# Dense max pass: block products taken in pairs over three two-bank PSUM slots, with one vector op per pair

A Trainium2 kernel in raw Bass, reviewed for correctness before it was run.

## The reference

~~~python
import numpy as np
import jax
import jax.numpy as jnp
def _softmax(x, axis=-1):
    return jax.nn.softmax(x, axis=axis)
def _gelu(x):
    return jax.nn.gelu(x, approximate=True)
def _silu(x):
    return jax.nn.silu(x)
def _sigmoid(x):
    return jax.nn.sigmoid(x)
def _layernorm(x, axis=-1, eps=1e-05):
    m = jnp.mean(x, axis=axis, keepdims=True)
    v = jnp.var(x, axis=axis, keepdims=True)
    return (x - m) / jnp.sqrt(v + eps)
def _scatter_add(tgt, idx, src, axis=0):
    return tgt.at[idx].add(src)
def _segment_sum(src, seg, n):
    return jax.ops.segment_sum(src, seg, n)
kernel_name = 'mk_gnn_preln_d1_gnn_r8_3820fc'
def setup_inputs(seed: int=0):
    np.random.seed(seed)
    _w = jnp.asarray
    def _rec_inputs():
        import jax
        import jax.numpy as jnp
        _gk = jax.random.key(seed)
        x = -0.0005121 + 1.001 * jax.random.normal(jax.random.fold_in(_gk, 1), (6250, 64), jnp.float32)
        _s = jax.random.randint(jax.random.fold_in(_gk, 2), (100000,), 0, 6250, jnp.int32)
        _d = jax.random.randint(jax.random.fold_in(_gk, 3), (100000,), 0, 6250, jnp.int32)
        _loop = jnp.arange(6250, dtype=jnp.int32)
        src = jnp.concatenate([_s, _d, _loop])
        dst = jnp.concatenate([_d, _s, _loop])
        _o = jnp.argsort(dst, stable=True)
        src = src[_o]
        dst = dst[_o]
        edge_attr_4 = -0.0005303 + 1.00001 * jax.random.normal(jax.random.fold_in(_gk, 12), (206250, 4), jnp.float32)
        return (x, src, dst, edge_attr_4)
    x, src, dst, edge_attr_4 = _rec_inputs()
    def _L0_gnn_setup():
        import jax, jax.numpy as jnp
        import numpy as np
        import math
        N_NODES = 6250
        N_EDGES = 62500
        HIDDEN = 64
        N_LAYERS = 4
        DELTA = 2.5
        N_AGG = 6
        N_SCALE = 3
        EPS_BN = 1e-05
        def _batchnorm(x, gamma, beta):
            mu = jnp.mean(x, axis=0)
            var = jnp.mean(jnp.square(x - mu), axis=0)
            return (x - mu) * jax.lax.rsqrt(var + EPS_BN) * gamma + beta
        def _pna_layer(h, src, dst, WM, bM, WU, bU, g_t, b_t, Wmix, bmix, g_o, b_o):
            n = h.shape[0]
            msg = jnp.concatenate([h[src], h[dst]], axis=1) @ WM + bM
            deg = jax.ops.segment_sum(jnp.ones(src.shape[0], h.dtype), dst, num_segments=n)
            denom = jnp.maximum(deg, 1.0)[:, None]
            s = jax.ops.segment_sum(msg, dst, num_segments=n)
            mean = s / denom
            mean_sq = jax.ops.segment_sum(msg * msg, dst, num_segments=n) / denom
            var = jax.nn.relu(mean_sq - mean * mean)
            std = jnp.sqrt(var + 1e-30)
            has = (deg > 0)[:, None]
            mx = jnp.where(has, jax.ops.segment_max(msg, dst, num_segments=n), 0.0)
            mn = jnp.where(has, jax.ops.segment_min(msg, dst, num_segments=n), 0.0)
            agg = jnp.concatenate([mean, mx, mn, std, var, s], axis=1)
            logD = jnp.log(deg + 1.0)[:, None]
            amp = logD / DELTA
            att = jnp.where(logD > 0, DELTA / jnp.where(logD > 0, logD, 1.0), 0.0)
            h_neigh = jnp.concatenate([agg, agg * amp, agg * att], axis=1)
            hu = jnp.concatenate([h, h_neigh], axis=1) @ WU + bU
            hu = hu * (1.0 / math.sqrt(n))
            hbn = _batchnorm(hu, g_t, b_t)
            hm = jax.nn.leaky_relu(hbn @ Wmix + bmix, 0.01)
            out = hm + h
            return jax.nn.relu(_batchnorm(out, g_o, b_o)) + h
        key = jax.random.key(seed)
        ks = jax.random.split(key, 12)
        d = HIDDEN
        L = N_LAYERS
        din_u = (N_AGG * N_SCALE + 1) * d
        return {'node_feat': jax.random.normal(ks[0], (N_NODES, d), jnp.float32), 'edge_feat': jax.random.normal(ks[1], (N_EDGES, 4), jnp.float32), 'edge_src': jax.random.randint(ks[2], (N_EDGES,), 0, N_NODES, jnp.int32), 'edge_dst': jax.random.randint(ks[3], (N_EDGES,), 0, N_NODES, jnp.int32), 'WM': jax.random.normal(ks[4], (L, 2 * d, d), jnp.float32) / math.sqrt(2 * d), 'bM': jnp.zeros((L, d), jnp.float32), 'WU': jax.random.normal(ks[5], (L, din_u, d), jnp.float32) / math.sqrt(din_u), 'bU': jnp.zeros((L, d), jnp.float32), 'gamma_t': jnp.ones((L, d), jnp.float32), 'beta_t': jnp.zeros((L, d), jnp.float32), 'Wmix': jax.random.normal(ks[6], (L, d, d), jnp.float32) / math.sqrt(d), 'bmix': jnp.zeros((L, d), jnp.float32), 'gamma_o': jnp.ones((L, d), jnp.float32), 'beta_o': jnp.zeros((L, d), jnp.float32)}
    _L0_gnn_all = _L0_gnn_setup()
    _L0_gnn_in = {k: v for k, v in _L0_gnn_all.items() if k in ('WM', 'bM', 'WU', 'bU', 'gamma_t', 'beta_t', 'Wmix', 'bmix', 'gamma_o', 'beta_o')}
    del _L0_gnn_all
    return {'x': x, 'src': src, 'dst': dst, 'edge_attr_4': edge_attr_4, 'L0_gnn_WM': _L0_gnn_in['WM'], 'L0_gnn_bM': _L0_gnn_in['bM'], 'L0_gnn_WU': _L0_gnn_in['WU'], 'L0_gnn_bU': _L0_gnn_in['bU'], 'L0_gnn_gamma_t': _L0_gnn_in['gamma_t'], 'L0_gnn_beta_t': _L0_gnn_in['beta_t'], 'L0_gnn_Wmix': _L0_gnn_in['Wmix'], 'L0_gnn_bmix': _L0_gnn_in['bmix'], 'L0_gnn_gamma_o': _L0_gnn_in['gamma_o'], 'L0_gnn_beta_o': _L0_gnn_in['beta_o']}
def reference(x, src, dst, edge_attr_4, L0_gnn_WM, L0_gnn_bM, L0_gnn_WU, L0_gnn_bU, L0_gnn_gamma_t, L0_gnn_beta_t, L0_gnn_Wmix, L0_gnn_bmix, L0_gnn_gamma_o, L0_gnn_beta_o):
    import jax
    import jax.numpy as jnp
    def _L0_gnn_ref(node_feat, edge_feat, edge_src, edge_dst, WM, bM, WU, bU, gamma_t, beta_t, Wmix, bmix, gamma_o, beta_o):
        import jax, jax.numpy as jnp
        import numpy as np
        import math
        N_NODES = 6250
        N_EDGES = 62500
        HIDDEN = 64
        N_LAYERS = 4
        DELTA = 2.5
        N_AGG = 6
        N_SCALE = 3
        EPS_BN = 1e-05
        def _batchnorm(x, gamma, beta):
            mu = jnp.mean(x, axis=0)
            var = jnp.mean(jnp.square(x - mu), axis=0)
            return (x - mu) * jax.lax.rsqrt(var + EPS_BN) * gamma + beta
        def _pna_layer(h, src, dst, WM, bM, WU, bU, g_t, b_t, Wmix, bmix, g_o, b_o):
            n = h.shape[0]
            msg = jnp.concatenate([h[src], h[dst]], axis=1) @ WM + bM
            deg = jax.ops.segment_sum(jnp.ones(src.shape[0], h.dtype), dst, num_segments=n)
            denom = jnp.maximum(deg, 1.0)[:, None]
            s = jax.ops.segment_sum(msg, dst, num_segments=n)
            mean = s / denom
            mean_sq = jax.ops.segment_sum(msg * msg, dst, num_segments=n) / denom
            var = jax.nn.relu(mean_sq - mean * mean)
            std = jnp.sqrt(var + 1e-30)
            has = (deg > 0)[:, None]
            mx = jnp.where(has, jax.ops.segment_max(msg, dst, num_segments=n), 0.0)
            mn = jnp.where(has, jax.ops.segment_min(msg, dst, num_segments=n), 0.0)
            agg = jnp.concatenate([mean, mx, mn, std, var, s], axis=1)
            logD = jnp.log(deg + 1.0)[:, None]
            amp = logD / DELTA
            att = jnp.where(logD > 0, DELTA / jnp.where(logD > 0, logD, 1.0), 0.0)
            h_neigh = jnp.concatenate([agg, agg * amp, agg * att], axis=1)
            hu = jnp.concatenate([h, h_neigh], axis=1) @ WU + bU
            hu = hu * (1.0 / math.sqrt(n))
            hbn = _batchnorm(hu, g_t, b_t)
            hm = jax.nn.leaky_relu(hbn @ Wmix + bmix, 0.01)
            out = hm + h
            return jax.nn.relu(_batchnorm(out, g_o, b_o)) + h
        del edge_feat
        h = node_feat
        for i in range(N_LAYERS):
            h = _pna_layer(h, edge_src, edge_dst, WM[i], bM[i], WU[i], bU[i], gamma_t[i], beta_t[i], Wmix[i], bmix[i], gamma_o[i], beta_o[i])
        return h
    h = jnp.maximum(_layernorm(x, axis=-1), 0.0)
    x = x + _L0_gnn_ref(h, edge_attr_4, src, dst, L0_gnn_WM, L0_gnn_bM, L0_gnn_WU, L0_gnn_bU, L0_gnn_gamma_t, L0_gnn_beta_t, L0_gnn_Wmix, L0_gnn_bmix, L0_gnn_gamma_o, L0_gnn_beta_o)
    return x
_drawn_inputs = setup_inputs
def setup_inputs(seed=0):
    import zlib
    import numpy as np
    out = dict(_drawn_inputs(seed))
    spreads = {'L0_gnn_bM': (0.0, 0.453),
     'L0_gnn_bU': (0.0, 0.8),
     'L0_gnn_gamma_t': (1.0, 0.2),
     'L0_gnn_beta_t': (0.0, 0.362),
     'L0_gnn_bmix': (0.0, 0.317),
     'L0_gnn_gamma_o': (1.0, 0.2),
     'L0_gnn_beta_o': (0.0, 0.1)}
    factors = {}
    for name, (base, spread) in spreads.items():
        noise = np.random.default_rng([zlib.crc32(name.encode()), seed]).standard_normal(out[name].shape)
        drawn = base * np.exp(spread * noise) if base else spread * noise
        out[name] = jnp.asarray(drawn.astype(out[name].dtype))
    for name, factor in factors.items():
        out[name] = (out[name] * factor).astype(out[name].dtype)
    return out
~~~

## The kernel before

This version passed the check below.

Parts that the change does not touch are left out, as marked.

~~~python
import math
from contextlib import ExitStack
import concourse.bass as bass
from concourse import mybir
F32, I32, I16, BF16 = mybir.dt.float32, mybir.dt.int32, mybir.dt.int16, mybir.dt.bfloat16
ALU = mybir.AluOpType
ACT = mybir.ActivationFunctionType
AX = mybir.AxisListType
ds = bass.ds
P = 128
N = 6250
E = 206250
D = 64
LAYERS = 4
AGGS = 6
DELTA = 2.5
EPS = 1e-5
HUGE = 3.0e38
NP = 125
TILES = 50
HALF = 25
FC = HALF * NP
BATCH = 4
BATCHES = -(-HALF // BATCH)
WIDE = BATCH * NP
STEPS = [slice(m * WIDE, min((m + 1) * WIDE, FC)) for m in range(BATCHES)]
BLOCK = 550
BLOCKS = E // BLOCK
SEARCHES = TILES + 1
PICKED = [0, 6, 17, 34, SEARCHES]
FOUND_FIRST = 40
ROUND = 64
WIN_STEP, WIN = 16, ROUND + 16
WINDOWS = E // WIN_STEP + 1
WIN_DIRECT = (E - WIN) // WIN_STEP + 1
TAIL0 = WIN_DIRECT * WIN_STEP
TAIL_REAL = E - TAIL0
TAIL = (WINDOWS - WIN_DIRECT - 1) * WIN_STEP + WIN
LIST = TILES * ROUND
CH = 482
NCH = 13
QP = CH * NCH
BLOCK_W = 9 * D // 2
RING = 5
STREAM, GROUPS = 5, TILES // RING
BLOCK_BITS = -(1 << 23) + 0xFF80
GB = RING * CH
EBLK = 3
VROWS = TILES // 2
SEL = 64 + VROWS - 1
RT = TILES
TT = RT + 1
DUMMY = RT
ACCW = 4 * D
def planned():
# ... lines 56 to 73 left out
PLAN = planned()
ROUNDS = PLAN[0]
WIDTH = [sum(c > r for c in PLAN) for r in range(ROUNDS)]
FIRST = [sum(WIDTH[:r]) for r in range(ROUNDS + 1)]
STATIC = FIRST[ROUNDS]
GC, RING_G = 3, 5
BY_ROUND = [(r, t, min(GC, WIDTH[r] - t)) for r in range(ROUNDS) for t in range(0, WIDTH[r], GC)]
SPREAD = [(k + 0.5) / len(part) for part in ([g for g in BY_ROUND if g[2] > 1], [g for g in BY_ROUND if g[2] == 1])
          for k in range(len(part))]
COL_GROUPS = [g for _, g in sorted(zip(SPREAD, sorted(BY_ROUND, key=lambda g: g[2] == 1)))]
LEAD = [g for g in COL_GROUPS if g[1] >= HALF][:14]
COL_GROUPS = LEAD + [g for g in COL_GROUPS if g not in LEAD]
SLOT_COLS = [sum(w for _, _, w in COL_GROUPS[b::RING_G]) for b in range(RING_G)]
COL_SPANS = [(64, 584), (56, 574)]
REST = RT * ROUND
BINS = ROUND + 4
COUNTING = P
BIG_TILES = -(-(E // (ROUND + 1)) // P)
BIG_GROUP = 4
BT = BINS * TILES
SCAN_CHUNKS = 8
SCAN = BT // SCAN_CHUNKS
PAY = D + 4
W_BB, W_U0, W_MIX, W_BM, W_U, W_COL = 0, 128, 256, 384, 448, 1024
W_ALL = W_COL + 6
C_BMIX, C_GT, C_BT, C_GO, C_BO, C_BU = (W_COL + i for i in range(6))
PAIRS = [(1, 2), (0, 5), (3, 4)]
M_GROUPS = [(0, 4, 8), (4, 10, 24), (10, 16, 32), (16, 23, 40), (23, HALF, TILES)]
REST_LOADS = 6 + 6 + 12 + 1
# ... lines 103 to 107 left out
ORDER = [s for m in range(BATCHES) for s in blocks_of(m)]
BATCH_AT = [m for m in range(BATCHES) for _ in blocks_of(m)]
def build(nc, x, src, dst, WM, bM, WU, bU, gamma_t, beta_t, Wmix, bmix, gamma_o, beta_o, out):
    assert E == BLOCKS * BLOCK and BLOCKS <= 512 and N == NP * TILES
    assert BT == SCAN * SCAN_CHUNKS and SCAN <= 512 and QP >= N
    windows = nc.dram_tensor("windows", (WINDOWS, WIN), I32).ap()
    pos_d = nc.dram_tensor("pos_d", (RT * P, PAY), I32).ap()
    table = nc.dram_tensor("table", (N, 2 * D), F32).ap()
    left = nc.dram_tensor("left", (RT * P, ACCW), F32).ap()
    ohd = nc.dram_tensor("ohd", (NCH * GROUPS, NP + 1, GB), BF16).ap()
    vd = nc.dram_tensor("vd", (TILES, QP), BF16).ap()
    dense_d = nc.dram_tensor("dense_d", (2, P, QP), F32).ap()
# ... lines 120 to 123 left out
    with ExitStack() as ctx:
        def sb(name, shape, dt=F32):
            return ctx.enter_context(nc.sbuf_tensor(name, shape, dt))
        def sem(name):
            return ctx.enter_context(nc.semaphore(name))
        accL = sb("accL", [P, TT * ACCW])
        split = sb("split", [P, TILES, 3, 3 * D], BF16)
        RE = sb("RE", [P, (STREAM + 2) * GB // 2])
# ... lines 132 to 135 left out
        CNT = sb("CNT", [P, RT])
        W = sb("W", [P, W_ALL])
        WAB = sb("WAB", [P, LAYERS, P])
        ident = sb("ident", [P, P])
        fold = sb("fold", [P, P])
        HD = sb("HD", [P, TILES, 2])
        AA = sb("AA", [P, TILES, 2])
        RDEN = sb("RDEN", [P, TILES])
# ... lines 144 to 148 left out
        bins64 = sb("bins64", [P, ROUND])
        tops_of, first_of, extra_of, number_of = (sb(f"round_{n}", [1, ROUND], I32) for n in ("tops", "first", "extra", "number"))
        sums_u = sb("sums_u", [P, HALF])
        sqs_u = sb("sqs_u", [P, HALF])
        sums_o = sb("sums_o", [P, BATCHES])
        sqs_o = sb("sqs_o", [P, BATCHES])
        col = sb("col", [P, 22])
        extra = sb("extra", [1, 1], I32)
        turns = sb("turns", [1, 1], I32)
        bigbuf = sb("bigbuf", [P, 320])
        aggb = sb("aggb", [P, 1536])
        bank = [ctx.enter_context(nc.psum_tensor(f"bank{i}", [P, 512], F32)) for i in range(8)]
        G, SB = [bank[2 + i] for i in range(RING)], bank[7]
        TPS, APS, UPS, BPS = [bank[0], bank[1]], [bank[2], bank[3]], [bank[4], bank[5]], [bank[6], bank[7]]
        HPS = [UPS[k][:, 6 * D:6 * D + NP] for k in range(2)]
        (c_nmu, c_std, c_rstd, c_scale, c_bias, c_zb, c_sum, c_sq, c_about, c_off, c_slope, c_var, c_shift_u, c_shift_o,
         tiny, epsc, oneh, kb, answers, none, least, most) = (col[:, k:k + 1] for k in range(22))
        n_all, n_quart = float(FC), FC / 4
        back = RE[:, :].bitcast(BF16)
        BK = [back[:, b * GB:(b + 1) * GB] for b in range(STREAM)]
        VB = [back[:, b * GB:(b + 1) * GB] for b in range(STREAM, STREAM + 2)]
        accM = [scr[:, 0:CH], scr[:, CH:2 * CH]]
        stM = scr[:, 2 * CH:3 * CH]
        stS = scr[:, 3 * CH:4 * CH]
        HUT = scr[:, 0:FC]
        T = accL[:, 0:TILES * 2 * D].rearrange("p (a j f) -> p a j f", a=2, j=HALF)
        acc3 = accL[:, :].rearrange("p (t f) -> p t f", f=ACCW)
        OT = accL[:, 6500:6500 + FC]
        Z = accL[:, 9700:9700 + FC]
        spl = split[:, :, :, :].rearrange("p (a j) k w -> p a j k w", a=2)
        rest_r = aggb[:, 0:BATCH * 2 * P]
        ring = rows[:, 0:RING_G * GC, :]
        flat_split = split[:, :, :, :].rearrange("p s k w -> p (s k w)").bitcast(F32)
        MT, ST = (flat_split[:, k * BLOCK_W * HALF:k * BLOCK_W * HALF + 2 * FC] for k in range(2))
        Lv = accL[:, 0:TILES * ACCW].rearrange("p (a j f) -> p a j f", a=2, j=HALF)
# ... lines 184 to 187 left out
        SQ = flat_rows[:, 750:1006].rearrange("p (a f) -> p a f", a=2)
        mq = [flat_rows[:, 1006 + 256 * k:1262 + 256 * k].rearrange("p (a f) -> p a f", a=2) for k in range(2)]
        hu = [flat_rows[:, 1518 + 128 * k:1646 + 128 * k] for k in range(2)]
        BS = flat_rows[:, 1774:1902].rearrange("p (a f) -> p a f", a=2)
# ... lines 192 to 195 left out
        XF = flat_split[:, 0:LIST].rearrange("p (a j f) -> p a j f", a=2, j=HALF)
        OUTB = flat_split[:, LIST:2 * LIST].rearrange("p (a j f) -> p a j f", a=2, j=HALF)
# ... lines 198 to 211 left out
        LEN = small(TILES)
# ... lines 213 to 222 left out
        SELW = small((SEL + P + 1) // 2).bitcast(BF16)
# ... lines 224 to 243 left out
        WINB = accL[:, w0:w0 + TILES * WIN].rearrange("p (t w) -> p t w", w=WIN).bitcast(I32)
        KA, KB = accL[:, 0:LIST], accL[:, LIST:2 * LIST]
        tmpA, tmpB = accL[:, 2 * LIST:3 * LIST], accL[:, 3 * LIST:4 * LIST]
        XN = flat_split[:, 0:LIST].rearrange("p (t f) -> p t f", f=D)
# ... lines 248 to 250 left out
        KF = flat_split[:, 2 * LIST:3 * LIST]
        code = flat_split[:, 0:LIST // 2].bitcast(BF16)
        half_w = (FC + 1) // 2
        EB = [RE[:, k * half_w:(k + 1) * half_w].bitcast(BF16) for k in range(EBLK)]
        VI = flat_split[:, LIST:LIST + FC].bitcast(I32)
        scale_v = row_i[:, 0:1].bitcast(F32)
        codeT, V = (RE[:, k * half_w:(k + 1) * half_w].bitcast(BF16) for k in (EBLK, EBLK + 1))
        PAYB = accL[:, 9600:9600 + TILES * PAY].bitcast(I32).rearrange("p (t f) -> p t f", f=PAY)
# ... lines 259 to 268 left out
        big_idx = bigbuf[:, 296:296 + BIG_GROUP].bitcast(I32)
        names = (
            "ld_smp ld_x ld_wab tail_ld win_st dve_c pool_c v a passed "
            "smp_done smp_ps ndh_done c1_ps c1_done c2_done win_ready aligned "
            "h0_done h0_ps h0_ev "
            "codes codes_ps codes_ev hot_done ps1 ps1_used ps2 rank_done sc_pos pos_ld "
            "e_ready e_used v_ps v_int v_low v_ev vd_st cmp "
            "big_mx big_mx2 turns_done "
            "w_free w_rest a_ps t_ev tab_ready hi_done split_done cls tab_st blank cleared acc_ready "
            "g_ready g_used dense_done s_evac m_staged st_m st_s "
            "kb_done big_v big_ready big_next big_found big_rows big_added big_reset "
            "gathered listed own_done paid idx_ready summed added tops masked joined lf_sc "
            "t_ps t_used mq_ready sq_done x_ready agg_a agg_v at_ps at_ev u_ps hu_done ht_ps hut_ev fin_v shift "
            "row_sum sq_rows row_var fold_ps root aff1 ws_done zb_done mix_ps z_done leaky ot_done shift_o aff2 "
            "normed r_done h_next ld_xf fin_ps fin_ev fin_st").split()
        S = {n: sem(n) for n in names}
        blk_s = [sem(f"found{i}") for i in range(7)]
        col_g = blk_s[0:RING_G]
        SEARCHED = [16 * len(range(b, SEARCHES, 7)) for b in range(RING_G)]
# ... lines 288 to 297 left out
        def wait_at(eng, s, value):
            eng.wait_ge(S[s] if isinstance(s, str) else s, value)
        def chained(eng, name):
            n = [0]
# ... lines 302 to 307 left out
        BIG_STEPS = 17
        @block.sync
        def _(sp):
            with nc.allow_non_contiguous_dma(reason="one sample of each block"):
                sp.dma_start(samples_i[0:1, :], bass.AP(dst.tensor, 0, [[E, 1], [BLOCK, BLOCKS]])).then_inc(S["ld_smp"], 16)
            sp.wait_ge(S["dve_c"], 1)
            for a in range(2):
# ... lines 315 to 317 left out
            sp.dma_start(tail_i[0:1, 0:TAIL_REAL], src[TAIL0:E].rearrange("(p f) -> p f", p=1)).then_inc(S["tail_ld"], 16)
            sp.dma_start(windows[0:even, :], bass.AP(src.tensor, 0, [[WIN_STEP, even], [1, WIN]])).then_inc(S["win_st"], 16)
            sp.dma_start(windows[even:WIN_DIRECT, :],
                         bass.AP(src.tensor, even * WIN_STEP, [[WIN_STEP, WIN_DIRECT - even], [1, WIN]])).then_inc(S["win_st"], 16)
            sp.wait_ge(S["tail_ld"], 16)
            for i in range(WINDOWS - WIN_DIRECT):
# ... lines 324 to 337 left out
            def fetch_numbers(c, g, slot):
                if not isinstance(c, int) or c * GROUPS + g >= 2:
                    wait(sp, "cmp", c * GROUPS + g - 1)
                sp.dma_start(VB[slot][0:NP + 1, :].rearrange("p (k n) -> p k n", k=RING),
                             numbers[g:g + 1, :, ds(c * CH, CH)].to_broadcast([NP + 1, RING, CH])).then_inc(vb_ld[slot], 16)
            def fetch_after(c, g):
                if g + 2 < GROUPS:
# ... lines 345 to 357 left out
            def fetch(l, c, g, ahead):
                wait(sp, "dense_done", (l * NCH + c) * GROUPS + g + 2)
                sp.dma_start(BK[g % STREAM][0:NP + 1, :],
                             ohd[ds(ahead, 1), :, :].rearrange("o p n -> (o p) n")).then_inc(oh_ld[g % STREAM], 16)
# ... lines 362 to 405 left out
        def _(act):
# ... lines 407 to 417 left out
            for j in range(HALF):
                act.wait_ge(S["h0_ps"], j + 1)
                nc.scalar.copy(hT[:, j * NP:(j + 1) * NP], bank[2 + j % 2][:, 0:NP]).then_inc(S["h0_ev"], 1)
            act.wait_ge(S["h0_ev"], HALF)
            for m in range(BATCHES):
                act.sem_inc(S["h_next"])
            for m, r in enumerate(STEPS):
                act.wait_ge(S["codes_ps"], m + 1)
                nc.scalar.copy(codeT[:, r], bank[m % 2][:, 0:r.stop - r.start]).then_inc(S["codes_ev"], 1)
            act.wait_ge(S["v_ps"], 1)
            for m, r in enumerate(STEPS):
                nc.scalar.activation(VI[:, r], bank[m][:, 0:r.stop - r.start], ACT.Copy, scale=scale_v).then_inc(S["v_int"], 1)
            act.wait_ge(S["own_done"], 1)
            nc.scalar.copy(PAYB[:, :, 0:ROUND].rearrange("p t j -> p j t"),
# ... lines 432 to 435 left out
            with act.Fori(0, LAYERS) as l:
                def turned(m):
                    j0, n = batch_of(m)
                    wait(act, "a_ps", l * BATCHES + m + 1)
                    nc.scalar.copy(T[0:NP, :, j0:j0 + n, 0:D],
                                   G[m % RING][0:NP, 0:n * P].rearrange("p (j a f) -> p a j f", a=2, f=D)).then_inc(S["t_ev"], 1)
                def evacuate(c):
                    wait(act, "dense_done", (l * NCH + c + 1) * GROUPS + 1)
                    wait(act, "st_s", (l * NCH + c) * 16 + 16)
                    nc.scalar.copy(stS, SB[:, 0:CH]).then_inc(S["s_evac"], 1)
                def store_chunk(c):
                    wait(act, "s_evac", l * NCH + c + 2)
                    nc.scalar.dma_start(dense_d[1, :, ds(c * CH, CH)], stS).then_inc(S["st_s"], 16)
                    wait(act, "m_staged", l * NCH + c + 1)
                    nc.scalar.dma_start(dense_d[0, :, ds(c * CH, CH)], stM).then_inc(S["st_m"], 16)
                def table_part(m):
                    j0, n = batch_of(m)
# ... lines 453 to 496 left out
                def load_dense(g):
                    j0, j1, after = M_GROUPS[g]
                    chunks = NCH - 1 if j1 * 2 * NP <= (NCH - 1) * CH else NCH
                    wait(act, "dense_done", (l * NCH + NCH - 1) * GROUPS + -(-after // RING) + 1)
                    wait(act, "st_m", (l * NCH + chunks) * 16 + 16)
                    wait(act, "st_s", (l * NCH + chunks) * 16 + 16)
                    r = slice(j0 * 2 * NP, j1 * 2 * NP)
                    for k, v in enumerate((MT, ST)):
# ... lines 505 to 528 left out
                def evacuate_features(j):
                    for k in range(2):
# ... lines 531 to 533 left out
                        nc.scalar.copy(aggT[k], APS[k][:, 0:3 * NP]).then_inc(S["at_ev"], 1)
                def turn(j):
                    i = l * HALF + j
                    if j * NP < 2 * CH <= (j + 1) * NP:
                        wait(act, "st_m", (l + 1) * (16 * NCH) + 16)
                        wait(act, "st_s", (l + 1) * (16 * NCH) + 16)
                    wait(act, "ht_ps", i + 1)
                    nc.scalar.activation(HUT[:, j * NP:(j + 1) * NP], HPS[j % 2], ACT.Identity, bias=W[:, C_BU:C_BU + 1],
# ... lines 542 to 563 left out
                def root(n, scale2):
                    wait(act, "fold_ps", l * 5 + 3 * n + 2)
                    nc.scalar.activation(c_std, bank[7][:, 0:1], ACT.Sqrt, bias=epsc, scale=scale2 / N).then_inc(S["root"], 1)
                root(0, 1.0 / N)
                wait(act, "zb_done", l + 1)
                for m in range(BATCHES + 2):
                    if m < BATCHES:
                        r = STEPS[m]
                        wait(act, "mix_ps", l * BATCHES + m + 1)
                        nc.scalar.activation(Z[:, r], bank[m % 4][:, 0:r.stop - r.start], ACT.Identity, bias=c_zb).then_inc(S["z_done"], 1)
                    if m < 2:
                        continue
# ... lines 576 to 587 left out
        def _(pool):
# ... lines 589 to 620 left out
            with pool.Fori(0, LAYERS) as l:
# ... lines 622 to 633 left out
                NG = len(COL_GROUPS)
# ... lines 635 to 673 left out
        def _(dve):
# ... lines 675 to 742 left out
            nc.vector.memset(sqs_o[:, :], 0.0)
            nc.vector.nop().then_inc(S["big_added"], 1)
            nc.vector.nop().then_inc(S["gathered"], 16 * RT)
            nc.vector.nop().then_inc(S["idx_ready"], RT)
            nc.vector.nop().then_inc(S["added"], RT + 1)
            nc.vector.nop().then_inc(S["tops"], 1)
            nc.vector.nop().then_inc(S["joined"], RING_G)
            nc.vector.nop().then_inc(S["s_evac"], 1)
            nc.vector.nop().then_inc(S["w_free"], 1)
            nc.vector.nop().then_inc(S["g_used"], RING)
            nc.vector.nop().then_inc(S["dense_done"], 1)
            nc.vector.nop().then_inc(S["st_m"], 16)
            nc.vector.nop().then_inc(S["st_s"], 16)
            for b in range(STREAM):
                nc.vector.nop().then_inc(oh_ld[b], 16 * NCH * GROUPS // STREAM)
            def found_windows(i0, i1):
                r = slice(i0, i1)
                dve.wait_ge(S["c2_done"], min(i1 + 1, SEARCHES))
                step(nc.vector.scalar_tensor_tensor(rp[:, r], c1[:, r], float(BLOCK), c2[:, r], ALU.mult, ALU.add))
# ... lines 762 to 777 left out
            for k in range(4):
                nc.vector.tensor_scalar(offb[:, k, :], start_i[:, :], 8 >> k, None, ALU.bitwise_and)
            nc.vector.tensor_reduce(LT2[:, :], deg[:, :], AX.X, ALU.max).then_inc(S["big_mx"], 1)
            dve.wait_ge(S["ld_x"], 32)
            h03 = h0.rearrange("p (t f) -> p t f", f=D)
# ... lines 783 to 795 left out
            step(nc.vector.tensor_tensor(h03, h03, bcast(key.unsqueeze(2), b3), ALU.mult))
            nc.vector.tensor_scalar(h0, h0, 0.0, None, ALU.max).then_inc(S["h0_done"], 1)
            step(nc.vector.tensor_scalar(cnt[:, :], AA[:, :, 0], 0.5, None, ALU.max))
            nc.vector.tensor_scalar(AA[:, :, 0], AA[:, :, 0], 1.0 / DELTA, None, ALU.mult)
# ... lines 800 to 868 left out
            def of_block():
# ... lines 870 to 875 left out
                nc.vector.tensor_scalar(EB[k % EBLK][:, 0:2 * half_w], codeT[:, 0:2 * half_w], 2.0 ** (s - 61), 2.0 ** (s - 62),
                                        ALU.min, ALU.max).then_inc(S["e_ready"], 1)
                made[0] += 1
            stage = [0]
# ... lines 880 to 917 left out
            for k in range(SCAN_CHUNKS):
                dve.wait_ge(S["ps1"], k + 1)
                r = slice(k * SCAN, (k + 1) * SCAN)
                step(nc.vector.tensor_tensor_scan(before[:, r], onesf[:, 0:SCAN], bank[k][:, 0:SCAN],
                                                  before[:, k * SCAN - 1:k * SCAN] if k else 0.0, ALU.mult, ALU.add))
                nc.vector.nop().then_inc(S["ps1_used"], 1)
            upto = before.rearrange("p (c i) -> p i c", i=TILES)[0:1, TILES - 1, 1:ROUND + 1]
            step(nc.vector.tensor_scalar(tops_f[0:1, :], upto, 1.0 / P, 0.5 - 0.5 / P, ALU.mult, ALU.add))
# ... lines 926 to 947 left out
            dve.wait_ge(S["paid"], 1)
            nc.vector.nop().then_inc(S["t_ps"], 1)
            def further_rounds(l):
                nc.vector.memset(kb, float(ROUND)).then_inc(S["kb_done"], 1)
                wait(dve, "kb_done", (l * (more + 1)) + 1)
                with dve.Fori(0, more) as k:
                    with dve.Fori(0, BIG_TILES) as t:
# ... lines 955 to 970 left out
                        step(nc.vector.tensor_scalar(big_keep, big_past, -1.0, 1.0, ALU.mult, ALU.add))
                        nc.vector.nop().then_inc(S["big_ready"], 1)
                        dve.wait_ge(S["big_found"], 16)
                        cur, nxt, w = *big, WIN
# ... lines 975 to 1001 left out
            STEPS_ALL = 3 * BATCHES + 12 + 6 * HALF
# ... lines 1003 to 1008 left out
            def dense_part(l, numbers, chunks):
# ... lines 1010 to 1020 left out
                    step(ins)
                    for a in range(2):
                        ins = nc.vector.tensor_tensor(spl[0:NP, a, j0:j0 + n, 2, D:3 * D], r4[:, a],
                                                      spl[0:NP, a, j0:j0 + n, 1, D:3 * D], ALU.subtract)
                    step(ins)
                    for a in range(2):
                        ins = nc.vector.tensor_scalar(spl[0:NP, a, j0:j0 + n, :, 0:D], spl[0:NP, a, j0:j0 + n, :, D:2 * D],
                                                      -1.0, None, ALU.mult)
                    ins.then_inc(S["split_done"], 1)
                def greatest(n, k, first=False):
                    wait_at(dve, "g_ready", n + k + 1)
                    wait_at(dve, "g_used", n + k + RING - 1)
                    if first:
                        nc.vector.tensor_copy(accM[k % 2], G[k % RING][:, 0:CH]).then_inc(S["g_used"], 1)
                    else:
                        nc.vector.tensor_tensor(accM[k % 2], accM[k % 2], G[k % RING][:, 0:CH], ALU.max).then_inc(S["g_used"], 1)
                def close_chunk(c):
                    wait(dve, "g_used", (l * NCH + c + 1) * TILES + RING)
                    wait(dve, "st_m", (l * NCH + c) * 16 + 16)
                    nc.vector.tensor_tensor(stM, accM[0], accM[1], ALU.max).then_inc(S["m_staged"], 1)
                def compare(g):
                    b = g % STREAM
                    dve.wait_ge(vb_ld[g % 2], 16 * (g // 2 + 1))
                    if g >= STREAM:
                        dve.wait_ge(S["dense_done"], g - STREAM + 2)
                        dve.wait_ge(oh_st[b], 16 * (g // STREAM))
                    nc.vector.tensor_scalar(BK[b][0:NP + 1, :], VB[g % 2][0:NP + 1, :], answers[0:NP + 1, :], None,
                                            ALU.is_equal).then_inc(S["cmp"], 1)
                def columns_past_the_plan():
                    wait(dve, "joined", (l + 1) * NG + RING_G)
                    with dve.Fori(0, ROUND) as q:
                        extras, start, top, number = (
                            dve.value_load(v[0:1, ds(q, 1)], min_val=0, max_val=most)
# ... lines 1054 to 1067 left out
                NG = len(COL_GROUPS)
                def column_group(g, part):
# ... lines 1070 to 1074 left out
                    if part == 0:
                        wait_at(dve, col_g[b], l * (16 * SLOT_COLS[b]) + SEARCHED[b] + 16 * sum(w for _, _, w in COL_GROUPS[b:g + 1:RING_G]))
                        wait_at(dve, "tops", n + 1)
                        nc.vector.tensor_tensor(acc[:, :, 2 * D:3 * D], acc[:, :, 2 * D:3 * D], got[:, :, 0:D], ALU.max)
                        nc.vector.tensor_tensor(acc[:, :, 3 * D:4 * D], acc[:, :, 3 * D:4 * D], got[:, :, 0:D], ALU.min).then_inc(S["tops"], 1)
                    elif part == 1:
                        wait_at(dve, "tops", n + 2)
                        nc.vector.scalar_tensor_tensor(got, bcast(CNT[:, t:t + w].unsqueeze(2), [P, w, 2 * D]), float(r), got,
                                                       ALU.is_gt, ALU.mult).then_inc(S["masked"], 1)
                    else:
                        wait_at(dve, "masked", n + 1)
                        wait_at(dve, "joined", n + RING_G)
                        nc.vector.tensor_tensor(acc[:, :, 0:2 * D], acc[:, :, 0:2 * D], got, ALU.add).then_inc(S["joined"], 1)
                def columns_at(first, last):
                    done, due = 0, {}
                    for g, (_, _, w) in enumerate(COL_GROUPS):
# ... lines 1091 to 1095 left out
                def dense(n0, span):
# ... lines 1097 to 1104 left out
                    for c in chunks:
                        if c:
                            wait(dve, "m_staged", l * NCH + c)
                        for k in range(TILES):
                            at = c * TILES + k
                            if c == 0 and (k == 0 or BATCH_AT[k] != BATCH_AT[k - 1]) and BATCH_AT[k] + 1 < BATCHES:
                                parts(BATCH_AT[k] + 1)
                            if at == span[0] and numbers:
                                dve.wait_ge(S["pos_ld"], 16)
                                for o, v in ((1, first_r), (2, DEGr), (3, CNT)):
                                    nc.vector.tensor_copy(v[:, :], lists[:, :].rearrange("p (t f) -> p f t", f=PAY)[:, D + o, :]).then_inc(S["listed"], 1)
                                dve.wait_ge(S["listed"], 3)
                            if at == span[0]:
                                wait(dve, "cleared", l * 3 + 3)
                            if at == opened:
                                wait(dve, "acc_ready", l * 3 + 3)
                            greatest(n0 + c * TILES, k, k < 2)
                            if numbers and at % RING == 1 and at // RING + 2 < NCH * GROUPS:
                                compare(at // RING + 2)
                            for g, part in due.get(at, []):
                                column_group(g, part)
                            if at == span[1] + 3:
                                with dve.If(rest > 0):
                                    columns_past_the_plan()
                                with dve.If(more > 0):
                                    further_rounds(l)
                        close_chunk(c)
                dense(0 if numbers else l * (NCH * TILES), COL_SPANS[0 if numbers else 1])
            def node_part(l):
                step = counted(l)
                n_step[0] = 3 * BATCHES
                wait(dve, "w_rest", (l + 1) * (16 * REST_LOADS))
                def begun(ins):
                    n_step[0] += 1
                    ins.then_inc(S["cls"], 1)
                def settled():
                    wait(dve, "cls", l * STEPS_ALL + n_step[0])
# ... lines 1142 to 1215 left out
                WS = bigbuf[:, 0:P]
                nc.vector.tensor_scalar(WS, W[:, W_MIX:W_MIX + P], c_scale, None, ALU.mult).then_inc(S["ws_done"], 1)
                wait(dve, "fold_ps", l * 5 + 3)
                nc.vector.tensor_tensor(c_zb, bank[7][:, 0:1], W[:, C_BMIX:C_BMIX + 1], ALU.add).then_inc(S["zb_done"], 1)
                for m in range(BATCHES + 1):
                    if m < BATCHES:
                        r = STEPS[m]
                        wait(dve, "z_done", l * BATCHES + m + 1)
                        nc.vector.scalar_tensor_tensor(Z[:, r], Z[:, r], 0.01, Z[:, r], ALU.mult, ALU.max).then_inc(S["leaky"], 1)
                    if m == 0:
                        continue
# ... lines 1227 to 1234 left out
                for m in range(BATCHES):
# ... lines 1236 to 1242 left out
                    else:
                        wait(dve, "normed", l * (BATCHES - 3) + m - 2)
                        nc.vector.scalar_tensor_tensor(hT[:, r], OT[:, r], 0.0, hT[:, r], ALU.max, ALU.add).then_inc(S["h_next"], 1)
                assert n_step[0] == STEPS_ALL, n_step[0]
            dense_part(0, True, range(NCH))
# ... lines 1248 to 1260 left out
        def _(pe):
            id125 = ident[0:NP, 0:NP]
            pe.wait_ge(S["smp_done"], 1)
            pe.wait_ge(S["dve_c"], 1)
            nc.tensor.matmul(bank[7][:, 0:BLOCKS], onesf[0:1, 0:P], samples[0:1, :], start=True, stop=True).then_inc(S["smp_ps"], 1)
            pe.wait_ge(S["big_mx"], 1)
            nc.tensor.transpose(bank[7][0:1, P:2 * P], LT2[:, :], ident[:, :]).then_inc(S["big_mx2"], 1)
            pe.wait_ge(S["h0_done"], 2)
            h0v = h0.rearrange("p (j n) -> p j n", n=P)
            for j in range(HALF):
                if j >= 2:
                    pe.wait_ge(S["h0_ev"], j - 1)
                nc.tensor.transpose(bank[2 + j % 2][:, 0:NP], h0v[0:NP, j, :], id125).then_inc(S["h0_ps"], 1)
            pe.wait_ge(S["codes"], 1)
            codev = code.rearrange("p (n q) -> p q n", q=HALF)
# ... lines 1276 to 1295 left out
            for k in range(SCAN_CHUNKS):
                nc.tensor.matmul(bank[k][:, 0:SCAN], ones_bf[:, :], onehot[:, k * SCAN:(k + 1) * SCAN],
                                 start=True, stop=True).then_inc(S["ps1"], 1)
            for k in range(SCAN_CHUNKS):
                pe.wait_ge(S["ps1_used"], k + 1)
                nc.tensor.matmul(bank[k][:, 0:SCAN], below_bf[:, :], onehot[:, k * SCAN:(k + 1) * SCAN],
                                 start=True, stop=True).then_inc(S["ps2"], 1)
            pe.wait_ge(S["rank_done"], 1)
            pe.wait_ge(S["ld_wab"], 32)
            def fold_rows(value, ready, count):
                wait(pe, ready, count)
                nc.tensor.matmul(bank[7][:, 0:1], fold[:, :], value, start=True, stop=True).then_inc(S["fold_ps"], 1)
            def layer(l, stored):
                def sources():
                    for m in range(BATCHES):
                        j0, n = batch_of(m)
                        wait(pe, "h_next", l * BATCHES + m + 1)
                        if m >= RING:
                            wait(pe, "t_ev", l * BATCHES + m - RING + 1)
                        for j in range(j0, j0 + n):
                            o = (j - j0) * P
                            ins = nc.tensor.matmul(G[m % RING][0:NP, o:o + P], hT[:, j * NP:(j + 1) * NP],
                                                   WAB[:, ds(l, 1), :].rearrange("p l n -> p (l n)"), start=True, stop=True)
                        ins.then_inc(S["a_ps"], 1)
                def chunk(c, first, stored):
                    n = (l * NCH + c) * TILES
                    def columns_of(k, rows):
                        b = (k // RING) % STREAM
                        return BK[b][0:rows, (k % RING) * CH:(k % RING + 1) * CH]
                    def products(k):
                        for q in range(3):
                            ins = nc.tensor.matmul(G[k % RING][:, 0:CH], split[0:NP + 1, ORDER[k], q, 0:2 * D], columns_of(k, NP + 1),
                                                   start=q == 0, stop=q == 2)
                        ins.then_inc(S["g_ready"], 1)
                    def sums(k):
                        for q in range(3):
                            ins = nc.tensor.matmul(SB[:, 0:CH], split[0:NP, ORDER[k], q, D:3 * D], columns_of(k, NP),
                                                   start=k == 0 and q == 0, stop=k == TILES - 1 and q == 2)
                        if k % RING == RING - 1:
                            ins.then_inc(S["dense_done"], 1)
                    for k in range(TILES):
                        if k % RING == 0:
                            if stored:
                                wait_at(pe, oh_ld[(k // RING) % STREAM], (l * NCH + c) * (16 * GROUPS // STREAM) + 16 * (k // RING // STREAM) + 16)
                            else:
                                wait_at(pe, "cmp", c * GROUPS + k // RING + 1)
                        if first and (k == 0 or BATCH_AT[k] != BATCH_AT[k - 1]):
                            wait(pe, "split_done", l * BATCHES + BATCH_AT[k] + 1)
                            if k == 0:
                                wait(pe, "t_ev", (l + 1) * BATCHES)
                        wait_at(pe, "g_used", n + k + 1)
                        products(k)
                        if k == 1:
                            wait_at(pe, "s_evac", l * NCH + c + 1)
                            sums(0)
                        if k > 0:
                            sums(k)
                if stored:
                    fold_rows(c_sum, "row_sum", l * 2)
                    fold_rows(c_var, "row_var", l * 2)
                sources()
                chunk(0, True, stored)
                with pe.Fori(1, NCH) as c:
                    chunk(c, False, stored)
                wait(pe, "g_used", (l + 1) * (NCH * TILES) + RING)
                wait(pe, "s_evac", (l + 1) * NCH + 1)
                wait(pe, "w_rest", (l + 1) * (16 * REST_LOADS))
                def columns(j):
                    i = l * HALF + j
                    q = j % 2
                    for g, (j0, _, _) in enumerate(M_GROUPS):
                        if j == j0:
                            wait(pe, m_ld[g], l * 32 + 32)
                    if j >= 2:
                        wait(pe, "t_used", i - 1)
                    for k, v in enumerate((MT, ST)):
                        for a in range(2):
                            nc.tensor.transpose(TPS[q][0:NP, (2 * k + a) * P:(2 * k + a + 1) * P],
                                                v[:, (2 * j + a) * NP:(2 * j + a + 1) * NP], ident[:, :])
                    nc.tensor.matmul(BPS[q][0:NP, 0:P], hT[:, j * NP:(j + 1) * NP], W[:, W_BB:W_BB + P],
                                     start=True, stop=True).then_inc(S["t_ps"], 1)
                def features(j):
                    i = l * HALF + j
# ... lines 1379 to 1400 left out
                def back(j):
                    i = l * HALF + j
                    wait(pe, "hu_done", i + 1)
                    nc.tensor.transpose(HPS[j % 2], hu[j % 2][0:NP, :], id125).then_inc(S["ht_ps"], 1)
                columns(0)
                columns(1)
# ... lines 1407 to 1418 left out
                wait(pe, "aff1", l + 1)
                nc.tensor.matmul(bank[7][:, 0:1], W[:, W_MIX:W_MIX + P], c_bias, start=True, stop=True).then_inc(S["fold_ps"], 1)
                wait(pe, "ws_done", l + 1)
                for m, r in enumerate(STEPS):
                    if m >= 4:
                        wait(pe, "z_done", l * BATCHES + m - 3)
                    nc.tensor.matmul(bank[m % 4][:, 0:r.stop - r.start], bigbuf[:, 0:P], HUT[:, r], start=True, stop=True).then_inc(S["mix_ps"], 1)
            layer(0, False)
            with pe.Fori(1, LAYERS) as l:
# ... lines 1428 to 1431 left out
            for j in range(HALF):
                if j >= 2:
                    pe.wait_ge(S["fin_ev"], j - 1)
                nc.tensor.transpose(bank[j % 2][0:NP, 0:P], hT[:, j * NP:(j + 1) * NP], ident[:, :]).then_inc(S["fin_ps"], 1)
_INS = ["x", "src", "dst", "WM", "bM", "WU", "bU", "gamma_t", "beta_t", "Wmix", "bmix", "gamma_o", "beta_o"]
def kernel(**inputs):
# ... lines 1438 to 1442 left out
    for name in _INS:
        a = np.ascontiguousarray(inputs[name if name in ("x", "src", "dst") else "L0_gnn_" + name])
        arrays[f"in_{name}"] = a
        args.append(nc.dram_tensor(f"in_{name}", a.shape, mybir.dt.from_np(a.dtype), kind="ExternalInput").ap())
    out = nc.dram_tensor("out_x", (N, D), F32, kind="ExternalOutput").ap()
# ... lines 1448 to 1451 left out
~~~

## The change

The dense pass takes a running max over 50 source blocks per chunk, with one VectorE instruction reading one PSUM bank per block. The new code writes the products of two successive blocks into two neighbouring banks, so that one VectorE instruction of 2 × 482 columns evacuates both and the instruction count is halved. PSUM becomes one eight-bank tensor with three rotating pairs on banks 1 to 6. The two running maxima become twice as wide and are folded together at the end of each chunk, and the TensorE chunk loop is unrolled by three so that the slot of every pair is known at build time.

~~~diff
--- before.py
+++ after.py
@@ -42,8 +42,9 @@
 QP = CH * NCH
 BLOCK_W = 9 * D // 2
 RING = 5
 STREAM, GROUPS = 5, TILES // RING
+TWINS, PAIRED = 3, TILES // 2
 BLOCK_BITS = -(1 << 23) + 0xFF80
 GB = RING * CH
 EBLK = 3
 VROWS = TILES // 2
@@ -156,19 +157,22 @@
         extra = sb("extra", [1, 1], I32)
         turns = sb("turns", [1, 1], I32)
         bigbuf = sb("bigbuf", [P, 320])
         aggb = sb("aggb", [P, 1536])
-        bank = [ctx.enter_context(nc.psum_tensor(f"bank{i}", [P, 512], F32)) for i in range(8)]
+        banks = ctx.enter_context(nc.psum_tensor("banks", [P, 8, 512], F32))
+        bank = [banks[:, i, :] for i in range(8)]
         G, SB = [bank[2 + i] for i in range(RING)], bank[7]
+        twin = [banks[:, 1 + 2 * i:3 + 2 * i, 0:CH] for i in range(TWINS)]
         TPS, APS, UPS, BPS = [bank[0], bank[1]], [bank[2], bank[3]], [bank[4], bank[5]], [bank[6], bank[7]]
         HPS = [UPS[k][:, 6 * D:6 * D + NP] for k in range(2)]
         (c_nmu, c_std, c_rstd, c_scale, c_bias, c_zb, c_sum, c_sq, c_about, c_off, c_slope, c_var, c_shift_u, c_shift_o,
          tiny, epsc, oneh, kb, answers, none, least, most) = (col[:, k:k + 1] for k in range(22))
         n_all, n_quart = float(FC), FC / 4
         back = RE[:, :].bitcast(BF16)
         BK = [back[:, b * GB:(b + 1) * GB] for b in range(STREAM)]
         VB = [back[:, b * GB:(b + 1) * GB] for b in range(STREAM, STREAM + 2)]
-        accM = [scr[:, 0:CH], scr[:, CH:2 * CH]]
+        wideM = [scr[:, k:k + 2 * CH] for k in (0, 4 * CH)]
+        accM = [v.rearrange("p (k q) -> p k q", k=2) for v in wideM]
         stM = scr[:, 2 * CH:3 * CH]
         stS = scr[:, 3 * CH:4 * CH]
         HUT = scr[:, 0:FC]
         T = accL[:, 0:TILES * 2 * D].rearrange("p (a j f) -> p a j f", a=2, j=HALF)
@@ -274,9 +278,9 @@
             "codes codes_ps codes_ev hot_done ps1 ps1_used ps2 rank_done sc_pos pos_ld "
             "e_ready e_used v_ps v_int v_low v_ev vd_st cmp "
             "big_mx big_mx2 turns_done "
             "w_free w_rest a_ps t_ev tab_ready hi_done split_done cls tab_st blank cleared acc_ready "
-            "g_ready g_used dense_done s_evac m_staged st_m st_s "
+            "g_ready g_used dense_done s_evac halved m_staged st_m st_s "
             "kb_done big_v big_ready big_next big_found big_rows big_added big_reset "
             "gathered listed own_done paid idx_ready summed added tops masked joined lf_sc "
             "t_ps t_used mq_ready sq_done x_ready agg_a agg_v at_ps at_ev u_ps hu_done ht_ps hut_ev fin_v shift "
             "row_sum sq_rows row_var fold_ps root aff1 ws_done zb_done mix_ps z_done leaky ot_done shift_o aff2 "
@@ -748,9 +752,9 @@
             nc.vector.nop().then_inc(S["tops"], 1)
             nc.vector.nop().then_inc(S["joined"], RING_G)
             nc.vector.nop().then_inc(S["s_evac"], 1)
             nc.vector.nop().then_inc(S["w_free"], 1)
-            nc.vector.nop().then_inc(S["g_used"], RING)
+            nc.vector.nop().then_inc(S["g_used"], TWINS)
             nc.vector.nop().then_inc(S["dense_done"], 1)
             nc.vector.nop().then_inc(S["st_m"], 16)
             nc.vector.nop().then_inc(S["st_s"], 16)
             for b in range(STREAM):
@@ -1026,19 +1030,22 @@
                     for a in range(2):
                         ins = nc.vector.tensor_scalar(spl[0:NP, a, j0:j0 + n, :, 0:D], spl[0:NP, a, j0:j0 + n, :, D:2 * D],
                                                       -1.0, None, ALU.mult)
                     ins.then_inc(S["split_done"], 1)
-                def greatest(n, k, first=False):
-                    wait_at(dve, "g_ready", n + k + 1)
-                    wait_at(dve, "g_used", n + k + RING - 1)
-                    if first:
-                        nc.vector.tensor_copy(accM[k % 2], G[k % RING][:, 0:CH]).then_inc(S["g_used"], 1)
+                def greatest(n, c, p):
+                    wait_at(dve, "g_ready", n + p + 1)
+                    wait_at(dve, "g_used", n + p + TWINS - 1)
+                    got = twin[(c + p) % TWINS]
+                    if p < 2:
+                        nc.vector.tensor_copy(accM[p % 2], got).then_inc(S["g_used"], 1)
                     else:
-                        nc.vector.tensor_tensor(accM[k % 2], accM[k % 2], G[k % RING][:, 0:CH], ALU.max).then_inc(S["g_used"], 1)
+                        nc.vector.tensor_tensor(accM[p % 2], accM[p % 2], got, ALU.max).then_inc(S["g_used"], 1)
                 def close_chunk(c):
-                    wait(dve, "g_used", (l * NCH + c + 1) * TILES + RING)
+                    wait(dve, "g_used", (l * NCH + c + 1) * PAIRED + TWINS)
+                    nc.vector.tensor_tensor(wideM[0], wideM[0], wideM[1], ALU.max).then_inc(S["halved"], 1)
                     wait(dve, "st_m", (l * NCH + c) * 16 + 16)
-                    nc.vector.tensor_tensor(stM, accM[0], accM[1], ALU.max).then_inc(S["m_staged"], 1)
+                    wait(dve, "halved", l * NCH + c + 1)
+                    nc.vector.tensor_tensor(stM, wideM[0][:, 0:CH], wideM[0][:, CH:2 * CH], ALU.max).then_inc(S["m_staged"], 1)
                 def compare(g):
                     b = g % STREAM
                     dve.wait_ge(vb_ld[g % 2], 16 * (g // 2 + 1))
                     if g >= STREAM:
@@ -1117,9 +1124,10 @@
                             if at == span[0]:
                                 wait(dve, "cleared", l * 3 + 3)
                             if at == opened:
                                 wait(dve, "acc_ready", l * 3 + 3)
-                            greatest(n0 + c * TILES, k, k < 2)
+                            if k % 2 == 0:
+                                greatest(n0 + c * PAIRED, c, k // 2)
                             if numbers and at % RING == 1 and at // RING + 2 < NCH * GROUPS:
                                 compare(at // RING + 2)
                             for g, part in due.get(at, []):
                                 column_group(g, part)
@@ -1128,9 +1136,9 @@
                                     columns_past_the_plan()
                                 with dve.If(more > 0):
                                     further_rounds(l)
                         close_chunk(c)
-                dense(0 if numbers else l * (NCH * TILES), COL_SPANS[0 if numbers else 1])
+                dense(0 if numbers else l * (NCH * PAIRED), COL_SPANS[0 if numbers else 1])
             def node_part(l):
                 step = counted(l)
                 n_step[0] = 3 * BATCHES
                 wait(dve, "w_rest", (l + 1) * (16 * REST_LOADS))
@@ -1316,18 +1324,19 @@
                             o = (j - j0) * P
                             ins = nc.tensor.matmul(G[m % RING][0:NP, o:o + P], hT[:, j * NP:(j + 1) * NP],
                                                    WAB[:, ds(l, 1), :].rearrange("p l n -> p (l n)"), start=True, stop=True)
                         ins.then_inc(S["a_ps"], 1)
-                def chunk(c, first, stored):
-                    n = (l * NCH + c) * TILES
+                def chunk(c, phase, first, stored):
+                    n = (l * NCH + c) * PAIRED
                     def columns_of(k, rows):
                         b = (k // RING) % STREAM
                         return BK[b][0:rows, (k % RING) * CH:(k % RING + 1) * CH]
                     def products(k):
                         for q in range(3):
-                            ins = nc.tensor.matmul(G[k % RING][:, 0:CH], split[0:NP + 1, ORDER[k], q, 0:2 * D], columns_of(k, NP + 1),
-                                                   start=q == 0, stop=q == 2)
-                        ins.then_inc(S["g_ready"], 1)
+                            ins = nc.tensor.matmul(twin[(phase + k // 2) % TWINS][:, k % 2, :], split[0:NP + 1, ORDER[k], q, 0:2 * D],
+                                                   columns_of(k, NP + 1), start=q == 0, stop=q == 2)
+                        if k % 2:
+                            ins.then_inc(S["g_ready"], 1)
                     def sums(k):
                         for q in range(3):
                             ins = nc.tensor.matmul(SB[:, 0:CH], split[0:NP, ORDER[k], q, D:3 * D], columns_of(k, NP),
                                                    start=k == 0 and q == 0, stop=k == TILES - 1 and q == 2)
@@ -1342,23 +1351,25 @@
                         if first and (k == 0 or BATCH_AT[k] != BATCH_AT[k - 1]):
                             wait(pe, "split_done", l * BATCHES + BATCH_AT[k] + 1)
                             if k == 0:
                                 wait(pe, "t_ev", (l + 1) * BATCHES)
-                        wait_at(pe, "g_used", n + k + 1)
+                        if k % 2 == 0:
+                            wait_at(pe, "g_used", n + k // 2 + 1)
                         products(k)
                         if k == 1:
                             wait_at(pe, "s_evac", l * NCH + c + 1)
-                            sums(0)
-                        if k > 0:
+                        if k % 2:
+                            sums(k - 1)
                             sums(k)
                 if stored:
                     fold_rows(c_sum, "row_sum", l * 2)
                     fold_rows(c_var, "row_var", l * 2)
                 sources()
-                chunk(0, True, stored)
-                with pe.Fori(1, NCH) as c:
-                    chunk(c, False, stored)
-                wait(pe, "g_used", (l + 1) * (NCH * TILES) + RING)
+                chunk(0, 0, True, stored)
+                with pe.Fori(0, (NCH - 1) // TWINS) as turn:
+                    for d in range(1, TWINS + 1):
+                        chunk(turn * TWINS + d, d, False, stored)
+                wait(pe, "g_used", (l + 1) * (NCH * PAIRED) + TWINS)
                 wait(pe, "s_evac", (l + 1) * NCH + 1)
                 wait(pe, "w_rest", (l + 1) * (16 * REST_LOADS))
                 def columns(j):
                     i = l * HALF + j
~~~

## The check

The check is the build for the chip, then a run in the instruction-level simulator with its race detector on. The run must end, and the outputs must be finite and agree with the reference within bounds. The ways it can end:

A. it passes
B. a data race: two accesses to the same memory (SBUF, PSUM or DRAM) that nothing orders, a PSUM bank conflict among them
C. a semaphore race: a wait that different increments can meet, or an increment or clear that is not ordered with a wait and can change what the wait sees
D. deadlock or hang: instructions wait on each other for ever, whether the build finds the cycle, the simulator stops, or the run times out
E. NaN or inf turns up in an output or on the way
F. wrong values: finite, but they differ from the reference by more than the check allows
G. a read of memory that was never written or still holds another tile's data, or an access out of bounds
H. the build refuses the kernel: no space, an operand or instruction that the hardware rules do not allow, or a check of the builder such as low-precision accumulation
I. the chip stops the program with an error

## The review, before the run

**PSUM slots.** `twin` covers banks 1-2, 3-4 and 5-6, while `SB` stays on bank 7. TensorE picks `twin[(phase + k // 2) % TWINS]` and VectorE picks `twin[(c + p) % TWINS]`. A chunk has 25 pairs and 25 mod 3 = 1, so each chunk moves the start by one slot. The loop `pe.Fori(0, (NCH - 1) // TWINS)` makes four turns with d = 1, 2, 3. That gives c = 1..12, and c mod 3 equals d mod 3 every time. A layer has 325 pairs (1 mod 3), yet both engines restart at slot 0. This is safe because TensorE first waits for `(l + 1) * (NCH * PAIRED) + TWINS`, which means everything has been read.

**`g_used`.** It is seeded with 3. Before pair i, TensorE waits for i + 1, so pairs up to i-3 have been read, and i-3 is the previous user of that slot. VectorE waits for `n + p + TWINS - 1`, so pair p-2 is complete; that is the last writer of `accM[p % 2]`. `close_chunk` waits for 25(c+1)+3 in layer 0, which is all pairs. `g_ready` rises once per odd k, after both banks are complete, because TensorE finishes in order.

**Bank 1, new to this pass.** Its earlier users are setup, `TPS[1]` and the mix matmuls `bank[m % 4]`. The mix reads finish at `z_done`, which leads through `leaky` and the output normalisation to `h_next`, and `sources()` waits for that. The visible setup scan is followed by `rank_done`. `sources()` uses banks 2 to 6, and the first product waits for `t_ev` of all seven batches.

**Delayed sums.** `sums(k - 1)` now runs at odd k. For an even group, the last block 5g+4 is summed at k = 5g+5, after the wait for group g+1. That could make a cycle.
- With stored one-hots, group g+1 reuses the buffer of group g-4, so there is none.
- In layer 0, `compare(g+1)` is issued at block 5(g-1)+1 and needs only groups up to g-4. There is none.
- Group 9 ends at k = 49, which is odd, so nothing crosses a chunk.
- `dense_done` still follows every product and sum of its group, so the reloads of `BK` and the writes of `MT` and `ST` over `split` stay ordered.

**Batch boundaries in chunk 0.** Batches hold 8 blocks (the last holds 2), so boundaries are at even k and no pair straddles one. VectorE makes batch m+1 at the start of batch m, before it waits for that pair.

**SBUF.** `wideM` occupies columns 0–964 and 1928–2892. `stM` and `stS` lie between them, at 964–1928. `HUT` requires 3125 columns of `scr`, so 2892 fits. ScalarE writes `HUT` after `m_staged` of the last chunk, which follows `halved`. The next layer writes the maxima after `g_ready`, behind the mix matmuls that read `HUT`. Within a layer, `if c:` waits for `m_staged` before the maxima are reused. `halved` rises once per chunk and is awaited at `l * NCH + c + 1`.

**Shapes and rules.** `got` and `accM` are both [128, 2, 482]. Each matmul still writes 482 fp32 columns of one bank. VectorE has only one PSUM input. The Trainium skill's PSUM page reports VectorE reads that step into the next bank as measured, and its advanced-details page allows one instruction to read several banks. `bank[i]` is now an access pattern rather than a tensor, and its visible uses only slice and rearrange it. One more semaphore fits.

**Numerics.** The max is exact under regrouping, and the flat fold followed by the fold of halves covers all 50 blocks. The sums keep their k order.

**Least trusted.** `scr` columns 1928–2892 are newly written in the dense pass. Setup scratch whose placement is not shown might still be read there in layer 0, for example by a late scatter. Work before `rank_done` is ordered through TensorE, and `lists` at 3400 columns would not fit in the 3125 that `HUT` needs. No visible line puts a live value there.

Chances: A 84%, B 5%, C 1%, D 3%, E 1%, F 2%, G 1%, H 3%, I 0%.

Forecast: A

## The result

The version passed the check. It also gave the right result on a Trainium2 chip.

## Which parts matter

Each of these was run through the same check:

- the change without its part at lines 752 to 1040 (from `nc.vector.nop().then_inc(S["g_used"], RING)`) of the kernel before: was refused by the build ("AssertionError: tensor_tensor free size mismatch: AP[0] has 964 elements per partition, AP[2] has 482 elements per partition /   line 1252, in _: dense_part(0, True, range(NCH)) /   line 1137, in dense_part: dense(0 if numbers else l * (NCH * PAIRED), COL_SPANS[0 if numbers else 1])")

## Why

The change holds because both engines compute the same slot for every pair, and because the places that count pairs use the same numbers.

**Slot agreement.** TensorE writes `twin[(phase + k // 2) % TWINS]` and VectorE reads `twin[(c + p) % TWINS]`. A chunk has 25 pairs and 25 mod 3 is 1, so the slot order shifts by one at each chunk. TensorE's chunk loop runs on the machine, so the Python index into `twin` must be fixed when the kernel is built. The new loop takes chunks in threes with `chunk(turn * TWINS + d, d, False, stored)`. Four turns give c = 1 to 12, and c mod 3 equals d mod 3 each time.

A constant phase of 0 would have broken this. In chunk 1 TensorE would write its first pair to slot 0 while VectorE read slot 1. Pair 24 of chunk 0 also lies in slot 0, and the `g_used` wait would not yet cover its read (not run).

**Slot reuse.** The seed is `nc.vector.nop().then_inc(S["g_used"], TWINS)`, which is 3. Before pair i TensorE waits for i + 1, so pairs up to i − 3 have been read, and within a layer i − 3 is the slot's last user. Between layers both engines restart at slot 0 although 325 mod 3 is 1; there the wait for `(l + 1) * (NCH * PAIRED) + TWINS` shows that every pair has been read. Had the seed stayed at 5, the wait would have proved reads only up to i − 5, and a slot could be overwritten before its read (not run). With that seed VectorE's wait of `n + p + TWINS - 1` would also no longer prove that pair p − 2, the last writer of `accM[p % 2]`, had finished.

**Readiness.** `if k % 2:` gates the increment of `g_ready`, so it rises once per pair, after the second bank's last matmul. A layer adds 13 × 25 = 325 on both sides. `n0` uses `l * (NCH * PAIRED)` and TensorE uses `(l * NCH + c) * PAIRED`.

**Sums that run one block later.** In an even group the last sum now follows the wait for the next group. In layer 0 that next group's one-hots come from `compare(at // RING + 2)`, issued two groups ahead. `compare(g+1)` waits for `dense_done` of only g − 2, one of which is the seed, so it needs groups up to g − 4. No cycle forms. `dense_done` still follows all products and sums of its group, so a `BK` buffer is not reloaded early.

**Bank 1.** The dense pass did not use it before. The mix matmuls `bank[m % 4]` did. Their `z_done` leads to `leaky` and on to `h_next`, which `sources()` awaits ahead of the first product. The passing run covers the setup uses as well.

**Folding.** The second max in `close_chunk` reads what the first wrote on the same engine. `wait(dve, "halved", l * NCH + c + 1)` orders them. The Trainium skill's page "VectorE: DVE Perf Modes" says back-to-back program order is not enough for such a read. The two accumulators sit at columns 0–964 and 1928–2892 of `scr`, either side of `stM` and `stS`, so a staged store in flight is not overwritten.

**What the runs decide.** Without the part at lines 752 to 1040, the build refuses a `tensor_tensor` of 964 against 482 elements. The new call `greatest(n0 + c * PAIRED, c, k // 2)` meets the old signature there. Its third argument is 0 at k = 0, so the `tensor_tensor` branch comes first. That run shows that the wide accumulators and the VectorE code must change together. It stopped before simulation, so it tests no semaphore count. No run isolates the seed, the phase or the `halved` wait. Their part in the pass rests on the counting above. No timing is shown.

## On a chip

A simulator pass leaves open whether one VectorE read really steps from one PSUM bank into the next on silicon; the Trainium skill's page "SBUF — State Buffer" reports this as measured for float32 reads. The version gave the right result on a Trainium2 chip.

## The review in hindsight

The forecast was right. The step that decided it was working out 25 mod 3 = 1 and checking that c mod 3 equals d mod 3 for c = 1 to 12, together with the `g_used` seed of 3 against both waits. The layer-0 check of the delayed sums, with `compare(g+1)` needing only groups up to g − 4, closed the most likely deadlock.

Three steps were weaker than they read. "`lists` at 3400 columns would not fit in the 3125 that `HUT` needs" treats a lower bound as the size: `HUT = scr[:, 0:FC]` shows that `scr` has at least 3125 columns, not that it has no more. The same part did name `scr` as the least trusted place, and the pass settles it. "One more semaphore fits" was given without a count. The measured read into the next bank was credited to the skill's PSUM page, but it stands on its SBUF page.

## What to carry to other kernels

When work on a rotating buffer is regrouped, recompute every number that counted the old unit: the seed, both engines' waits, the per-loop base and the final wait. If the group count per trip is not a multiple of the slot count, check that both engines carry the same phase into each trip, that a phase which restarts does so after every slot has been read, and that a loop run on the machine is unrolled enough to fix it. Change the accumulator's shape and the instructions that read it together; here the build refused one without the other, but a build check of shapes says nothing about the counts.
